# A change to a kernel

A Trainium2 kernel in raw Bass for eight cores. Each change is traced through the code before it is run; then its result is given, and at the end why.

## The inputs

From the reference program:

~~~python
kernel_name = 'mk_vit_tower_d1_tok_img768_r4_cf57db'
~~~

The reference program's inputs, by name, type and shape, before any split over the cores:

~~~text
x: float32 [32, 96, 96, 3]
L0_tok_W: float32 [768, 192]
L0_tok_b: float32 [192]
L0_tok_emb_table: float32 [38, 192]
L0_attn_w_qkv: float32 [576, 192]
L0_attn_w_proj: float32 [192, 192]
L0_attn_b_proj: float32 [192]
L0_ffn_ln1_g: float32 [192]
L0_ffn_ln1_b: float32 [192]
L0_ffn_in_proj_w: float32 [576, 192]
L0_ffn_in_proj_b: float32 [576]
L0_ffn_out_proj_w: float32 [192, 192]
L0_ffn_out_proj_b: float32 [192]
L0_ffn_ln2_g: float32 [192]
L0_ffn_ln2_b: float32 [192]
L0_ffn_router_w: float32 [8, 192]
L0_ffn_router_b: float32 [8]
L0_ffn_w1: float32 [8, 192, 768]
L0_ffn_b1: float32 [8, 768]
L0_ffn_w2: float32 [8, 768, 192]
L0_ffn_b2: float32 [8, 192]
~~~

## The kernel

This version passes the check below. Parts that the changes do not touch are left out, as marked.

~~~python
from contextlib import ExitStack
import numpy as np
import concourse.bass as bass
from concourse import mybir
F32 = mybir.dt.float32
ALU = mybir.AluOpType
ACT = mybir.ActivationFunctionType
AX = mybir.AxisListType
CORES, IMAGES, GRID, PATCH, D = 8, 32, 6, 16, 192
OWN = IMAGES // CORES
OTHERS = IMAGES - OWN
NPATCH = GRID * GRID
TOK = NPATCH + 1
S = TOK + 1
PADS = 64 - TOK
PD = PATCH * PATCH * 3
PC = PD // 128
PIECES = 3
KB = D // 2
OT = 2
PER = OWN // OT
OR = PER * S
XT = 8
XR = OTHERS * NPATCH // XT
TILES = OT + XT
TILE_ROWS = [OR] * OT + [XR] * XT
OWN_COLS = OWN * S
TR = PER * TOK
MC = OWN * TOK
COLS = OWN_COLS + OTHERS * NPATCH
H, DH = 12, 16
HU = 3
NU = H // HU
NG = NU // 2
R = HU * S
UW = 64
UNITS = IMAGES * NU
ITERS = 6
NP = H // 2
HG = H // 4
HP = 128
ALPHA = float(min(np.roots([1.0, 7.0, 15.0, 13.0]).real))
BETA = 7.0 + ALPHA
SHIFT = 13.0 / ALPHA / BETA
STEP = 0.25 * ALPHA * BETA
GROUPS = 4
E, DFF = 8, 768
FC = DFF // 128
EU = E * FC
RING = 12
H_BANKS = 6
FIRST_BLOCK = 8
BLOCKS = [range(0, FIRST_BLOCK)] + [range(j, min(j + H_BANKS, EU)) for j in range(FIRST_BLOCK, EU, H_BANKS)]
KC = D // 64
OUT_ROWS = [slice(0, 32), slice(32, TOK)]
def hidden_bank(j):
    return j % 4 if j < FIRST_BLOCK else (j - FIRST_BLOCK) % H_BANKS
SPREAD = 3
WARM_UP = 7
FILL = {(0, 3): 11, (1, 3): 5, (0, 9): 8, (1, 9): 4, (1, 12): 3}
GELU_FILL = 6
LATE = [(0, 11), (1, 11), (1, 12)]
EPS = 1e-5
SCALE = DH ** -0.5
ROOT = float(np.float32(np.sqrt(PADS)))
BIG = 3.0e38
CHUNK_TILES = 2
CHUNK_IMAGES = CHUNK_TILES * XR // NPATCH
CHUNKS = [(0, OWN, 0, OT)] + [(OWN + i * CHUNK_IMAGES, CHUNK_IMAGES, OT + i * CHUNK_TILES, CHUNK_TILES)
                              for i in range(XT // CHUNK_TILES)]
HALVES = 2
KEY_IMAGES = OWN + 2 * CHUNK_IMAGES
def key_image(img):
    return img if img < OWN else OWN + (img - OWN) % (2 * CHUNK_IMAGES)
HALF_ROWS = [slice(0, 64), slice(64, 128)]
BATCHES = [(0, OWN, g, 0) for g in range(NG)]
# ... lines 77 to 80 left out
def last_batch(chunk):
    return max(b for b, batch in enumerate(BATCHES) if batch[3] == chunk)
BATCH_UNITS = [n * HALVES for _, n, _, _ in BATCHES]
UNIT0 = [sum(BATCH_UNITS[:b]) for b in range(len(BATCHES))]
OWN_UNITS = OWN * NU
PAIRS = len(BATCHES) // NG
SUM_ROWS = 64 + HU * PAIRS
SUM_COLS = max(BATCH_UNITS) * S
C_ID = 0
C_SHIFT = C_ID + 128
C_W = C_SHIFT + S
C_HEAD = C_W + 1
C_ONE = C_HEAD + HU
C_HALF = C_ONE + 128
C_STACK = C_HALF + 1
C_SEL = C_STACK + 64
C_COLS = C_SEL + 64 + HU * (PAIRS - 1)
def build(nc, pat_own, pat_oth, w_tok, pos, b_tok, consts, wqk1, wv1, wproj1, bproj1, wqk2, bq2, bk2, wv2, bv2,
          wproj2, bproj2, affine, affine2, router, b_router, w1, w2, b1, b2, pick, out):
    with ExitStack() as ctx:
        embedding = ExitStack()
        scoring = ExitStack()
        def sb(name, shape, stack=ctx):
            return stack.enter_context(nc.sbuf_tensor(f"{name}_sb", shape, F32))
        def sem(name):
            return ctx.enter_context(nc.semaphore(name))
        def sems(name, n):
            return [sem(f"{name}{i}") for i in range(n)]
# ... lines 109 to 115 left out
        X = [sb(f"x_{s}", [128, NP, S]) for s in range(OWN)]
        V = [sb(f"v_{s}", [128, NP, S]) for s in range(OWN)]
        W = [sb(f"w_{s}", [128, NP, S]) for s in range(OWN)]
        gall = [sb(f"gall_{s}", [128, NP, S]) for s in range(OWN)]
        at = sb("at", [S, OWN, H, S])
# ... lines 121 to 180 left out
        wproj = [sb(f"wproj{l}", [(KB, 128)[l], (NG, HG)[l], D]) for l in range(2)]
        bproj = [sb(f"bproj{l}", [OR, D]) for l in range(2)]
        bq = sb("bq", [128, NG, HU])
        bk = sb("bk", [128, NG])
        bv = sb("bv", [128, HG, OR])
# ... lines 186 to 204 left out
        an = sb("an", [R, OWN, NU, S])
        vs = sb("vs", [S, OWN, D])
        ubd = sb("ubd", [128, OWN, NP, 2 * DH])
# ... lines 208 to 212 left out
        ps = ctx.enter_context(nc.psum_tensor("ps", [128, 8, 512], F32))
        bank = [ps[:, i, :] for i in range(8)]
        emb_bank, qk_bank, tr_bank, sc_bank, cs_bank = bank[0:2], bank[2:4], bank[4], bank[5:7], bank[7]
        at_bank = tr_bank, emb_bank[1]
        U_ORDER = [OWN - 1, *range(OWN - 1)]
        u_bank = [qk_bank[0], qk_bank[1], sc_bank[1], cs_bank]
        inv_bank = [bank[0], bank[1], bank[4], bank[5]]
        spread_max = bank[4][:, 256:512]
        chain_bank = [bank[0:4], bank[4:8]]
        def at2_bank(t, s):
            return chain_bank[t][(0, 3)[s % PER]]
# ... lines 224 to 237 left out
        emb_ps, h_done, xn_done, xt_ps, xt_sb = sem("emb_ps"), sem("h_done"), sem("xn_done"), sem("xt_ps"), sem("xt_sb")
        qk_ps, qk_sb = sem("qk_ps"), sem("qk_sb")
        sc_ps, sub_done, exp_done, rz_done, en_done, cs_ps = (sem("sc_ps"), sem("sub_done"), sem("exp_done"), sem("rz_done"),
                                                              sem("en_done"), sem("cs_ps"))
        an_done, at_ps, at_sb, gram_ps, gram_sb = sem("an_done"), sem("at_ps"), sem("at_sb"), sem("gram_ps"), sem("gram_sb")
        v_ps, v_sb, u_ps, u_sb = sem("v_ps"), sem("v_sb"), sem("u_ps"), sem("u_sb")
# ... lines 244 to 246 left out
        zeroed3 = sem("zeroed3")
        bias_ps, bias_sb = sem("bias_ps"), sem("bias_sb")
# ... lines 249 to 265 left out
        GROUP_PIECES = HALVES + HU
        QK_PIECES = NG * GROUP_PIECES
        class Steps:
            def __init__(self, eng, sem_):
                self.eng, self.sem, self.n = eng, sem_, 0
            def done(self, ins):
                self.n += 1
                ins.then_inc(self.sem, 1)
            def wait(self):
                self.eng.wait_ge(self.sem, self.n)
        def tokens(ap):
            return ap.rearrange("p (s n) -> p s n", n=S)[:, :, 0:TOK]
        def token_cols(t):
            return slice(t * TR, (t + 1) * TR)
        def cols(i):
            return slice(i * OR, (i + 1) * OR) if i < OT else slice(OWN_COLS + (i - OT) * XR, OWN_COLS + (i - OT + 1) * XR)
        def wide(ap, n):
            return ap.unsqueeze(2).to_broadcast([ap.shape[0], ap.shape[1], n])
        def pairs(b):
            return b[0:HP, 0:NP * S].rearrange("p (a n) -> p a n", n=S)
        def images_of(t):
            return range(t * PER, (t + 1) * PER)
        def unit_view(b, n, w=S):
            return b[0:R, 0:n * w].rearrange("p (a n) -> p a n", n=w)
        PE_ORDER = ("E0 E1 E2 T0 W8 E3 T1 Q0 T2 E4 T3 S0 Q1 E5 M0 S1 T4 E6 S2 T5 M1 Q2 E7 M2 S3 T6 E8 S4 T7 M3 "
                    "Q3 E9 S5 T8 M4 S6 T9 M5 Q4 A0 A1 M6 S7 A2 A3 V0 S8 V1 M7 G0 G1 G2 M8 G3").split()
        DVE_ORDER = ("F0 F1 B0 F2 B1 F3 B2 B3 F4 S0 S1 B4 N0 N1 F5 S2 S3 B5 N2 N3 F6 S4 S5 B6 N4 N5 F7 S6 S7 B7 N6 N7 F8 S8 S9 "
                     "B8 N8 N9 F9 S10 S11 B9 N10 N11 S12 S13 A0 N12 N13 S14 S15 N14 N15 S16 S17 N16 N17 G0 G1").split()
        ACT_ORDER = ("T0 T1 Q0 T2 T3 X0 X1 Q1 T4 X2 X3 T5 X4 X5 Q2 T6 X6 X7 T7 X8 X9 Q3 T8 X10 X11 T9 X12 X13 Q4 A0 A1 X14 X15 "
                     "A2 A3 V0 X16 X17 V1").split()
        POOL_ORDER = "R2 R3 R4 C0 N0 N1 R5 N2 N3 R6 N4 N5 R7 N6 N7 R8 N8 N9 R9 N10 N11 N12 N13 N14 N15 N16 N17".split()
        SEQUENCE = [("I", t, k) for k in range(2 * ITERS) for t in range(OT)]
        for k in range(11):
            SEQUENCE += [("C", 0, k), ("C", 1, k)]
        def spread_copy(copy, i):
            n = min(SPREAD, E - i * SPREAD)
            return copy(cb[:, i * SPREAD:i * SPREAD + n, :],
                        spread_bank[i][:, 0:n * MC].rearrange("p (e n) -> p e n", e=n))
        def out_features(copy, t):
            return copy(yt[:, :, t * OR:(t + 1) * OR].rearrange("p c (s n) -> p c s n", n=S)[:, :, :, 0:TOK],
                        y_bank[:, 0:KC * MC].rearrange("p (c s n) -> p c s n", c=KC, n=TOK)[:, :, t * PER:(t + 1) * PER, :])
        def run_sequence(inverse, chain):
            for kind, t, k in SEQUENCE:
                if kind == "I":
                    inverse(t, k)
                else:
                    chain(t, k)
        def run_experts(units, down, chain):
            for n, block_units in enumerate(BLOCKS):
                units(block_units)
                if n == 0:
                    for t, k in LATE:
                        chain(t, k)
                elif down:
                    down(BLOCKS[n - 1])
            if down:
                down(BLOCKS[-1])
        def run(order, steps):
            for step in order:
                steps[step[0]](int(step[1:]))
        @block.sync
        def _(sp):
# ... lines 328 to 343 left out
            for k, (lo, hi) in enumerate([(0, KB), (KB, D)]):
                sp.dma_start(wv[0][k][:, :], wv1[lo:hi, :]).then_inc(attn1_in, 16)
            sp.dma_start(wproj[0][:, :, :], wproj1).then_inc(attn1_in, 16)
            sp.dma_start(bproj[0][:, :], bproj1).then_inc(attn1_in, 16)
            for k, (lo, hi) in enumerate([(0, KB), (KB, D)]):
                sp.dma_start(wqk[1][k][:, :, :], wqk2[lo:hi, :, :]).then_inc(attn2_in, 16)
# ... lines 350 to 356 left out
            for e in range(E):
                sp.dma_start(w1t[:, e, :, :, :], w1[e]).then_inc(w1_in, 16)
            sp.wait_ge(cs_ps, len(BATCHES))
            for e in range(E):
                if e == 0:
# ... lines 362 to 366 left out
            for t in range(OT):
                sp.wait_ge(outs_done, t + 1)
                for rows in OUT_ROWS:
                    sp.dma_start(out[t * PER, rows, :], outs[rows, t, :]).then_inc(out_done, 16)
            sp.wait_ge(out_done, 16 * OWN * len(OUT_ROWS))
        QK1_IN, ATTN1_IN, ATTN2_IN, MOE_IN = 16 * 2, 16 * 4, 16 * 10, 16 * 6
        @block.tensor
        def _(pe):
            mm = nc.tensor.matmul
            def tr(dst, src, n):
                return nc.tensor.transpose(dst, src, ident[0:n, 0:n])
            def keep_busy(free_bank, n):
                for _ in range(n):
                    mm(free_bank[:, 0:128], idle[:, 0:128], idle[:, 0:128], start=True, stop=True)
            def clear(b):
                mm(b[:, 0:NP * S], idle[:, 0:128], idle[:, 0:NP * S], start=True, stop=True)
            pe.wait_ge(idle_ready, 1)
            for b in (0, 1, 4, 5):
                clear(bank[b])
            def embed(i):
                if i > 0:
                    pe.wait_ge(patches_in[i], 16)
                if i >= 2:
                    pe.wait_ge(h_done, i - 1)
                m = TILE_ROWS[i]
                for k in range(PC):
                    if i == 0 and k % (PC // PIECES) == 0:
                        pe.wait_ge(tok_in[k // (PC // PIECES)], 32)
                    src = pt_own[:, i, k, :] if i < OT else pt_oth[:, i - OT, k, :]
                    last = mm(emb_bank[i % 2][0:m, 0:D], src, wtok[:, k, :], start=(k == 0), stop=(k == PC - 1))
                last.then_inc(emb_ps, 1)
            def turn(i):
                if i == 0:
                    pe.wait_ge(consts_in, 16)
                pe.wait_ge(xn_done, i + 1)
                if i >= 1:
                    pe.wait_ge(xt_sb, i)
                m = TILE_ROWS[i]
                tr(tr_bank[0:KB, 0:m], xn[0:m, i % 2, 0:KB], m)
                tr(tr_bank[0:KB, 128:128 + m], xn[0:m, i % 2, KB:D], m).then_inc(xt_ps, 1)
            def qk(chunk):
                first, n, t0, nt_ = CHUNKS[chunk]
                cs = slice(cols(t0).start, cols(t0 + nt_ - 1).stop)
                width = cs.stop - cs.start
                if chunk == 0:
                    pe.wait_ge(qk1_in, QK1_IN)
                pe.wait_ge(xt_sb, t0 + nt_)
                for g in range(NG):
                    if chunk >= 1:
                        pe.wait_ge(qk_sb, (chunk - 1) * QK_PIECES + (g + 1) * GROUP_PIECES)
                    for kind in range(2):
                        dst = qk_bank[g][:, kind * width:(kind + 1) * width]
                        mm(dst, wqk[0][0][:, 2 * g + kind, :], xt[:, 0, cs], start=True, stop=False)
                        last = mm(dst, wqk[0][1][:, 2 * g + kind, :], xt[:, 1, cs], start=False, stop=True)
                    last.then_inc(qk_ps, 1)
            def scores(pair):
                for g in range(NG):
                    b = 2 * pair + g
                    img, n, _, chunk = BATCHES[b]
                    pe.wait_ge(qk_sb, QK_PIECES * chunk + GROUP_PIECES * (g + 1))
                    if b == 2:
                        pe.wait_ge(cls_done, 2 * NG)
                    if b >= 2:
                        pe.wait_ge(sub_done, b - 1)
                    for i in range(n):
                        c = i * HALVES * S
                        last = mm(sc_bank[g][0:R, c:c + HALVES * S], qm[:, g, img + i, :, :].rearrange("p h n -> p (h n)"),
                                  kt[:, g, key_image(img + i), :, :].rearrange("p k n -> p (k n)"), start=True, stop=True)
                    last.then_inc(sc_ps, 1)
            def sums(pair):
                pe.wait_ge(en_done, NG * (pair + 1))
                for g, rows in enumerate(HALF_ROWS):
                    b = NG * pair + g
                    n = BATCH_UNITS[b]
                    mm(cs_bank[rows, 0:n * S], sel[pair], ex[:, UNIT0[b]:UNIT0[b] + n, :].rearrange("p u n -> p (u n)"),
                       start=(pair == 0), stop=(pair == PAIRS - 1)).then_inc(cs_ps, 1)
            def own_at(s):
                pe.wait_ge(an_done, 2)
                if s == 0:
                    pe.wait_ge(xt_sb, TILES)
                    pe.wait_ge(h_done, TILES)
                elif s >= 2:
                    pe.wait_ge(at_sb, s - 1)
                for t in range(NU):
                    last = tr(at_bank[s % 2][0:S, t * R:(t + 1) * R], an[:, s, t, :], R)
                last.then_inc(at_ps, 1)
            def own_v(half):
                if half == 0:
                    pe.wait_ge(attn1_in, ATTN1_IN)
                    pe.wait_ge(qk_sb, QK_PIECES * len(CHUNKS))
                for i in range(PER):
                    s = half * PER + i
                    dst = qk_bank[half][0:S, i * D:(i + 1) * D]
                    tok = slice(s * S, (s + 1) * S)
                    mm(dst, xt[:, 0, tok], wv[0][0][:, :], start=True, stop=False)
                    last = mm(dst, xt[:, 1, tok], wv[0][1][:, :], start=False, stop=True)
                last.then_inc(v_ps, 1)
            def own_gram(s):
                pe.wait_ge(at_sb, s + 1)
                if s == 0:
                    clear(emb_bank[0])
                if s == 1:
                    pe.wait_ge(at_sb, OWN)
                    clear(emb_bank[1])
                if s >= 2:
                    pe.wait_ge(gram_sb, s - 1)
                for h in range(H):
                    p, rows = h // 2, slice(h % 2 * 64, h % 2 * 64 + S)
                    last = mm(emb_bank[s % 2][rows, p * S:(p + 1) * S], at[:, s, h, :], at[:, s, h, :], start=True, stop=True)
                last.then_inc(gram_ps, 1)
            def own_u(i):
                s = U_ORDER[i]
                if i == 0:
                    pe.wait_ge(v_sb, OT)
                for h in range(H):
                    p, rows = h // 2, slice(h % 2 * 64, h % 2 * 64 + S)
                    last = mm(u_bank[i][rows, p * DH:(p + 1) * DH], at[:, s, h, :], vs[:, s, h * DH:(h + 1) * DH],
                              start=True, stop=True)
                last.then_inc(u_ps, 1)
            run(PE_ORDER, {"W": lambda n: keep_busy(cs_bank, n), "E": embed, "T": turn, "Q": qk, "S": scores, "M": sums, "A": own_at, "G": own_gram, "V": own_v})
            pe.wait_ge(at_sb, OWN)
            clear(inv_bank[2])
            pe.wait_ge(sub_done, len(BATCHES))
            clear(inv_bank[3])
            pe.wait_ge(diag_done, 2)
            mm(spread_max[:, 0:2 * R], ones[0:R, :], diag[:, :, :].rearrange("p a n -> p (a n)"), start=True, stop=True)\
                .then_inc(spread_ps, 1)
            for i in range(OWN):
                own_u(i)
            def taken(sem_, n):
                pe.wait_ge(sem_, n)
                pe.sem_inc(sem_, -n)
            def products(s, left, right, seen=None):
                for h in range(H):
                    p, half, rows = h // 2, HALF_ROWS[h % 2], slice(h % 2 * 64, h % 2 * 64 + S)
                    last = mm(inv_bank[s][rows, p * S:(p + 1) * S], left[half, p, :], right[half, p, :], start=True, stop=True)
                    if h == 0 and seen:
                        last.then_inc(seen, 1)
                last.then_inc(half_ps[s], 1)
            def square(s):
                taken(x_done[s], 1)
                products(s, X[s], X[s], x_seen[s])
            def multiply(s):
                taken(vw_done[s], 2)
                products(s, V[s], W[s])
            def project(src, l, t, dst):
                n = (NG, HG)[l]
                for g in range(n):
                    last = mm(dst, src[:, t, g, :], wproj[l][:, g, :], start=(g == 0), stop=(g == n - 1))
                return last
            def features(t, dst):
                tr(dst[0:KB, 0:OR], xn2[:, t, 0:KB], OR)
                return tr(dst[0:KB, OR:2 * OR], xn2[:, t, KB:D], OR)
            def values2(t, i):
                tok = slice((t * PER + i) * S, (t * PER + i + 1) * S)
                dst = chain_bank[t][1][0:S, i * D:(i + 1) * D]
                mm(dst, x2[0][:, tok], wv[1][0][:, :], start=True, stop=False)
                mm(dst, x2[1][:, tok], wv[1][1][:, :], start=False, stop=True).then_inc(v2_ps[t], 1)
            def chain(t, k):
                C = chain_bank[t]
                tok = slice(t * OR, (t + 1) * OR)
                images = range(t * PER, (t + 1) * PER)
                if k == 0 and t == 0:
                    pe.wait_ge(u_sb, 2 * OWN)
                    pe.wait_ge(attn2_in, ATTN2_IN)
                    for g in range(HG):
                        last = mm(bank[2][0:OR, 0:D], bv[:, g, :], wproj[1][:, g, :], start=(g == 0), stop=(g == HG - 1))
                    last.then_inc(bias_ps, 1)
                if k == 0:
                    pe.wait_ge(u_sb, 2 * OWN)
                    for s in images:
                        pe.wait_ge(x_done[s], 1)
# ... lines 539 to 550 left out
                if k == 4:
                    pe.wait_ge(x2_sb, 2 * (t + 1))
                    if t == 0:
                        pe.wait_ge(attn2_in, ATTN2_IN)
                    for g in range(NG):
                        if t == g == 0:
                            pe.wait_ge(bias_sb, 1)
                        for kind in range(2):
                            dst = C[2 + g][:, kind * OR:(kind + 1) * OR]
# ... lines 560 to 581 left out
                if k == 7:
                    pe.wait_ge(v2_sb, t + 1)
                    pe.wait_ge(at2_sb, PER * (t + 1))
                    if t == 0:
                        pe.wait_ge(v2_end, 1)
# ... lines 587 to 655 left out
            def busy_chain(t, k):
                keep_busy(y_bank if k > 9 else bank[3], FILL.get((t, k), 0))
                chain(t, k)
# ... lines 659 to 667 left out
        def _(act):
            def copy(dst, src, scale=1.0):
                return nc.scalar.activation(dst, src, ACT.Copy, scale=scale)
            def turned(i):
                act.wait_ge(xt_ps, i + 1)
                m = TILE_ROWS[i]
                copy(xt[:, :, cols(i)], tr_bank[0:KB, 0:256].rearrange("p (k n) -> p k n", k=2)[:, :, 0:m]).then_inc(xt_sb, 1)
            def qk(chunk):
                first, n, _, _ = CHUNKS[chunk]
                toks = (0, S) if chunk == 0 else (1, TOK)
# ... lines 678 to 683 left out
                for g in range(NG):
                    act.wait_ge(qk_ps, chunk * NG + g + 1)
                    keys, queries = [qk_bank[g][:, i * width:(i + 1) * width].rearrange("p (b n) -> p b n", b=n) for i in range(2)]
                    for half, rows in enumerate(HALF_ROWS):
                        place = key_image(first)
                        copy(kt[rows, g, place:place + n, half, toks[0]:toks[1]], keys[rows]).then_inc(qk_sb, 1)
                    for h in range(HU):
                        copy(qm[:, g, first:first + n, h, toks[0]:toks[1]], queries, head[h]).then_inc(qk_sb, 1)
            def exp(b):
                act.wait_ge(sub_done, b + 1)
                part = ex[:, UNIT0[b]:UNIT0[b] + BATCH_UNITS[b], :]
                nc.scalar.activation(part, part, ACT.Exp, scale=SCALE).then_inc(exp_done, 1)
            def own_at(s):
                act.wait_ge(at_ps, s + 1)
                copy(at[:, s, :, :], at_bank[s % 2][0:S, 0:H * S].rearrange("p (h n) -> p h n", n=S)).then_inc(at_sb, 1)
            def own_v(half):
                act.wait_ge(v_ps, half + 1)
                copy(vs[:, half * PER:(half + 1) * PER, :],
                     qk_bank[half][0:S, 0:PER * D].rearrange("p (s n) -> p s n", s=PER)).then_inc(v_sb, 1)
            run(ACT_ORDER, {"T": turned, "Q": qk, "X": exp, "A": own_at, "V": own_v})
            def inverse(t, k):
                if t == k == 0:
                    act.wait_ge(cinv_done, 1)
                    act.wait_ge(gram_sb, OWN)
                    for s in (1, 3):
                        copy(X[s][0:HP, :, :], gall[s][0:HP, :, :], cinv[0:HP, :]).then_inc(x_done[s], 1)
                if k % 2 == 1:
                    for s in images_of(t):
                        act.wait_ge(half_ps[s], k + 1)
                        copy(X[s][0:HP, :, :], pairs(inv_bank[s]), STEP).then_inc(x_done[s], 1)
            def affine_out(dst, src, c, done):
                nc.scalar.activation(dst, src, ACT.Identity, bias=aff[:, c + 1:c + 2], scale=aff[:, c:c + 1]).then_inc(done, 1)
            def chain(t, k):
                C = chain_bank[t]
                tok = slice(t * OR, (t + 1) * OR)
                images = slice(t * PER, (t + 1) * PER)
                if k == 0:
                    act.wait_ge(nt_ps, t + 1)
                    copy(nt[:, t, :, :], C[0][0:KB, 0:NG * OR].rearrange("p (g n) -> p g n", g=NG)).then_inc(nt_sb, 1)
                if k == 3:
                    act.wait_ge(x2_ps, t + 1)
# ... lines 725 to 742 left out
                if k == 6:
                    act.wait_ge(v2_ps[t], PER)
                    copy(v2[:, images, 0:D], C[1][0:S, 0:PER * D].rearrange("p (s n) -> p s n", s=PER)).then_inc(v2_sb, 1)
                    for i in range(PER):
                        act.wait_ge(at2_ps, PER * t + i + 1)
                        copy(at[0:TOK, t * PER + i, :, :], at2_bank(t, i)[0:TOK, 0:H * S].rearrange("p (h n) -> p h n", n=S))\
                            .then_inc(at2_sb, 1)
                if k == 7:
                    act.wait_ge(ot_ps, t + 1)
                    copy(ot[:, t, :, :], C[2][:, 0:HG * OR].rearrange("p (g n) -> p g n", g=HG)).then_inc(ot_sb, 1)
                if k == 9:
                    act.wait_ge(xm_ps, t + 1)
# ... lines 755 to 772 left out
            def gelu(units):
                for j in units:
                    e, f = j // FC, j % FC
                    act.wait_ge(h_ps, j + 1)
                    if j >= RING:
                        act.wait_ge(down_done, j - RING + 1)
                    nc.scalar.activation(ht[:, j % RING, :], h_bank[hidden_bank(j)][:, 0:MC], ACT.Gelu, bias=b1t[:, e, f:f + 1])\
                        .then_inc(gelu_done, 1)
# ... lines 781 to 793 left out
        def _(dve):
            VE = nc.vector
            st = Steps(dve, dve_step)
            def front(i):
# ... lines 798 to 803 left out
                if i >= OT + 2:
                    dve.wait_ge(xn_done, i - 1)
                VE.tensor_tensor(h, emb_bank[i % 2][0:m, 0:D], posb[0:m, pattern, :], ALU.add).then_inc(h_done, 1)
                dve.wait_ge(h_done, i + 1)
                st.done(VE.bn_stats(stats[0:m, i % 2, :], h))
                st.wait()
                VE.bn_aggr(mv[0:m, i % 2, :], stats[0:m, i % 2, :]).then_inc(var_done, 1)
            def back(i):
                m, p = TILE_ROWS[i], i % 2
                h = hown[:, i, :] if i < OT else hx[:, p, :]
                dve.wait_ge(rstd_done, i + 1)
                if i >= 2:
                    dve.wait_ge(xt_ps, i - 1)
                VE.tensor_scalar(xn[0:m, p, :], h, mv[0:m, p, 0:1], rstd[0:m, p:p + 1], ALU.subtract, ALU.mult).then_inc(xn_done, 1)
            def shift(b):
                n, u0 = BATCH_UNITS[b], UNIT0[b]
                src = unit_view(sc_bank[b % 2], n)
                dve.wait_ge(sc_ps, b + 1)
                st.done(VE.tensor_reduce(mx[:, u0:u0 + n], src, axis=AX.X, op=ALU.max))
                st.wait()
                VE.tensor_tensor(ex[:, u0:u0 + n, :], src, wide(mx[:, u0:u0 + n], S), ALU.subtract).then_inc(sub_done, 1)
            def norm(b):
                n, u0 = BATCH_UNITS[b], UNIT0[b]
                us = slice(u0, u0 + n)
                dve.wait_ge(exp_done, b + 1)
                st.done(VE.tensor_reduce(zs[:, us], ex[:, us, :], axis=AX.X, op=ALU.add))
                st.wait()
                st.done(VE.scalar_tensor_tensor(zr[:, us], ex[:, us, S - 1], float(PADS - 1), zs[:, us], ALU.mult, ALU.add))
                st.wait()
                VE.reciprocal(rz[:, us], zr[:, us]).then_inc(rz_done, 1)
                dve.wait_ge(rz_done, b + 1)
                st.done(VE.tensor_tensor(rowsum[:, us], zr[:, us], rz[:, us], ALU.mult))
            def own_a(_):
                dve.wait_ge(consts_in, 16)
                for g in range(NG):
                    dve.wait_ge(en_done, g + 1)
                    units = ex[:, UNIT0[g]:UNIT0[g] + BATCH_UNITS[g], :].rearrange("p (s k) n -> p s k n", k=HALVES)
                    st.done(VE.tensor_scalar(an[:, :, g * HALVES:(g + 1) * HALVES, :], units, wcol, None, ALU.mult))
                st.wait()
                for g in range(NG):
                    pad = an[:, :, g * HALVES:(g + 1) * HALVES, S - 1]
                    VE.tensor_scalar(pad, pad, ROOT, None, ALU.mult).then_inc(an_done, 1)
            def own_g(s):
                dve.wait_ge(gram_ps, s + 1)
                VE.tensor_copy(gall[s][0:HP, :, :], pairs(emb_bank[s % 2])).then_inc(gram_sb, 1)
            def own_u(i):
                s = U_ORDER[i]
                if i == 0:
                    dve.wait_ge(zeroed3, 1)
                dve.wait_ge(u_ps, i + 1)
                for h in range(2):
                    rows = slice(h * 64, h * 64 + S)
                    VE.tensor_copy(ubd[rows, s, :, h * DH:(h + 1) * DH],
                                   u_bank[i][rows, 0:NP * DH].rearrange("p (a n) -> p a n", n=DH)).then_inc(u_sb, 1)
            VE.memset(idle[:, :], 0.0).then_inc(idle_ready, 1)
            st.done(VE.memset(red[:, :], 0.0))
            run(DVE_ORDER, {"F": front, "B": back, "S": shift, "N": norm, "A": own_a, "G": own_g})
            st.wait()
            st.done(VE.tensor_reduce(red[:, 0:1], rowsum[:, :], axis=AX.X, op=ALU.max))
            st.wait()
            VE.tensor_scalar(diag[:, 0, :], ident[0:R, 0:R], red[:, 0:1], None, ALU.mult).then_inc(diag_done, 1)
            dve.wait_ge(cs_ps, len(BATCHES))
            st.done(VE.tensor_reduce(red[0:SUM_ROWS, 1:2], cs_bank[0:SUM_ROWS, 0:SUM_COLS], axis=AX.X, op=ALU.max))
            st.wait()
            VE.tensor_scalar(diag[:, 1, :], ident[0:R, 0:R], red[:, 1:2], None, ALU.mult).then_inc(diag_done, 1)
            for s in range(2, OWN):
                own_g(s)
            dve.wait_ge(spread_ps, 1)
            st.done(VE.tensor_reduce(fin[:, 0:2], spread_max[:, 0:2 * R].rearrange("p (a n) -> p a n", n=R), axis=AX.X, op=ALU.max))
            st.wait()
# ... lines 874 to 879 left out
            def inverse(t, k):
                n = k // 2
                if t == k == 0:
                    for s in (0, 2):
                        VE.tensor_scalar(X[s][0:HP, :, :], gall[s][0:HP, :, :], cinv[0:HP, :], None, ALU.mult).then_inc(x_done[s], 1)
                    own_u(0)
                if k % 2 == 0:
                    for s in images_of(t):
                        dve.wait_ge(half_ps[s], k + 1)
                        VE.scalar_tensor_tensor(W[s][0:HP, :, :], pairs(inv_bank[s]), 1.0 / ALPHA, X[s][0:HP, :, :],
                                                ALU.mult, ALU.add).then_inc(vw_done[s], 1)
                        dve.wait_ge(r_done[s], n + 1)
                        VE.scalar_tensor_tensor(V[s][0:HP, :, :], pairs(inv_bank[s]), -1.0 / BETA, V[s][0:HP, :, :],
                                                ALU.mult, ALU.add).then_inc(vw_done[s], 1)
                if t == 0 and k < OWN - 1:
                    own_u(k + 1)
            def moments(t, src, after_, count):
                dve.wait_ge(after_, count)
                st.done(VE.bn_stats(stat2[:, t, :], src))
                st.wait()
                VE.bn_aggr(mv2[:, t, :], stat2[:, t, :]).then_inc(var2_done[t], 1)
            def normalize(t, dst, src, rs, rs_done, nth, done):
                dve.wait_ge(rs_done, nth)
                VE.tensor_scalar(dst, src, mv2[:, t, 0:1], rs[:, t:t + 1], ALU.subtract, ALU.mult).then_inc(done, 1)
            def chain(t, k):
                C = chain_bank[t]
                tok = slice(t * OR, (t + 1) * OR)
                images = slice(t * PER, (t + 1) * PER)
                if k == 1 and t == 0:
                    dve.wait_ge(bias_ps, 1)
                    VE.tensor_tensor(bproj[1][:, :], bproj[1][:, :], bank[2][0:OR, 0:D], ALU.add).then_inc(bias_sb, 1)
                if k == 1:
                    dve.wait_ge(hown_b, OT)
                    dve.wait_ge(proj_ps, t + 1)
                    VE.tensor_tensor(h2[:, t, :], hown[:, t, :], C[1][0:OR, 0:D], ALU.add).then_inc(h2_done, 1)
                    moments(t, h2[:, t, :], h2_done, t + 1)
                if k == 2:
                    normalize(t, xn2[:, t, :], h2[:, t, :], rs2, rstd2_done[t], 1, xn2_done)
                    normalize(t, u[:, t, :], h2[:, t, :], rsu, rstdu_done[t], 1, u_done)
                if k == 4:
# ... lines 920 to 924 left out
                    for half, rows in enumerate(HALF_ROWS):
                        VE.tensor_scalar(kt2[rows, 1, images, half, :], keys[rows], bk[rows, 1:2], None, ALU.add).then_inc(qk2_sb1, 1)
                    for h in range(HU):
                        VE.tensor_scalar(qm2[:, 1, images, h, :], queries, head[h], bq[:, 1, h:h + 1], ALU.mult, ALU.add)\
# ... lines 929 to 949 left out
                if k == 8:
                    dve.wait_ge(ub_done, t + 1)
                    dve.wait_ge(mix_ps, t + 1)
                    VE.tensor_tensor(xp[:, t, :], ub[:, t, :], C[0][0:OR, 0:D], ALU.add).then_inc(xp_done, 1)
                    moments(t, xp[:, t, :], xp_done, t + 1)
                if k == 9:
# ... lines 956 to 983 left out
            def weigh(units):
                if units.start == 0:
                    dve.wait_ge(cb_sb0, 2)
                    dve.wait_ge(cb_sb1, 1)
                for j in units:
                    dve.wait_ge(gelu_done, j + 1)
                    VE.tensor_tensor(ht[:, j % RING, :], ht[:, j % RING, :], cb[:, j // FC, :], ALU.mult).then_inc(hc_done, 1)
# ... lines 991 to 999 left out
        def _(pool):
            G = nc.gpsimd
            def inv_sqrt(dst, ve, var, nth, var_done, veps_done, rstd_done, factor=None, eps=EPS):
                pool.wait_ge(var_done, nth)
                if factor:
                    G.tensor_scalar(ve, var, factor, eps, ALU.mult, ALU.add).then_inc(veps_done, 1)
                else:
                    G.tensor_scalar(ve, var, eps, None, ALU.add).then_inc(veps_done, 1)
                pool.wait_ge(veps_done, nth)
                G.tensor_tensor(dst, ve, minus_half[0:dst.shape[0], :], ALU.pow).then_inc(rstd_done, 1)
            def tile(i):
                m, p = TILE_ROWS[i], i % 2
                inv_sqrt(rstd[0:m, p:p + 1], veps[0:m, p:p + 1], mv[0:m, p, 1:2], i + 1, var_done, veps_done, rstd_done)
            def softmax(b):
                us = slice(UNIT0[b], UNIT0[b] + BATCH_UNITS[b])
                pool.wait_ge(rz_done, b + 1)
                G.tensor_tensor(ex[:, us, :], ex[:, us, :], wide(rz[:, us], S), ALU.mult).then_inc(en_done, 1)
            def class_token(_):
                pool.wait_ge(qk_sb, QK_PIECES)
                for g in range(NG):
                    G.tensor_copy(qm[:, g, OWN:, :, 0], qm[:, g, 0, :, 0].unsqueeze(1).to_broadcast([128, OTHERS, HU]))\
                        .then_inc(cls_done, 1)
                    G.tensor_copy(kt[:, g, OWN:, :, 0], kt[:, g, 0, :, 0].unsqueeze(1).to_broadcast([128, KEY_IMAGES - OWN, HALVES])).then_inc(cls_done, 1)
# ... lines 1023 to 1034 left out
            run(POOL_ORDER, {"R": tile, "C": class_token, "N": softmax})
# ... lines 1036 to 1039 left out
            def inverse(t, k):
                if k % 2 == 0:
                    for s in images_of(t):
                        pool.wait_ge(x_seen[s], k // 2 + 1)
                        G.tensor_tensor(V[s][0:HP, :, :], X[s][0:HP, :, :], shift_eye.unsqueeze(1).to_broadcast([HP, NP, S]), ALU.add)\
                            .then_inc(r_done[s], 1)
# ... lines 1046 to 1064 left out
def core_images(c):
    return [(c * OWN + i) % IMAGES for i in range(IMAGES)]
def kernel(**inputs):
# ... lines 1068 to 1072 left out
    def by_feature(rows):
        return rows.reshape(rows.shape[0], PC, 128).transpose(2, 1, 0)
# ... lines 1075 to 1087 left out
    consts[:, C_STACK:C_STACK + 64] = np.tile(np.eye(64, dtype=f), (2, 1))
# ... lines 1089 to 1091 left out
        rows = slice(h * S, (h + 1) * S)
# ... lines 1093 to 1099 left out
    UF = HU * DH
    def qk_columns(w):
        o = np.zeros((w.shape[1], 2 * NG, 128), f)
        for g in range(NG):
            for kind in range(2):
                for half in range(2):
                    r0 = (1 - kind) * D + (2 * g + half) * UF
                    o[:, 2 * g + kind, half * 64:half * 64 + UF] = w[r0:r0 + UF].T
        return o
    def qk_layout(w):
        return qk_columns(w)
    def v_dense(w):
        return w[2 * D:].T
    def proj_dense(w):
        return w.T.reshape(NG, KB, D).transpose(1, 0, 2)
    def by_head(rows):
        o = np.zeros((4, 32, HG, rows.shape[1]), f)
        o[:, 0:DH] = rows.reshape(HG, 4, DH, rows.shape[1]).transpose(1, 2, 0, 3)
        return o.reshape(128, HG, rows.shape[1])
# ... lines 1119 to 1128 left out
    for n, name in enumerate(("g", "b")):
# ... lines 1130 to 1132 left out
        for c in range(KC):
            affine2[:, 2 * c + n] = np.tile(v2[c * 64:(c + 1) * 64], 2)
# ... lines 1135 to 1137 left out
    shared = {
        "w_tok": a["L0_tok_W"].reshape(PC, 128, D).transpose(1, 0, 2), "pos": pos, "b_tok": b_tok, "consts": consts,
        "wqk1": qk_layout(wq), "wv1": v_dense(wq), "wproj1": proj_dense(a["L0_attn_w_proj"]),
        "bproj1": np.tile(a["L0_attn_b_proj"], (OR, 1)),
        "wqk2": qk_layout(wi), "bq2": bq2, "bk2": bk2, "wv2": v_dense(wi),
        "bv2": by_head(np.tile(bi[2 * D:, None], (1, OR))),
        "wproj2": by_head(a["L0_ffn_out_proj_w"].T), "bproj2": np.tile(a["L0_ffn_out_proj_b"], (OR, 1)), "affine": affine,
        "affine2": affine2, "router": a["L0_ffn_router_w"].T.reshape(KC, 64, E).transpose(1, 0, 2), "b_router": np.tile(a["L0_ffn_router_b"], (OR, 1)),
# ... lines 1146 to 1160 left out
    aps = {k: nc.dram_tensor(k, v.shape, F32, kind="ExternalInput").ap() for k, v in in_maps[0].items()}
    out = nc.dram_tensor("out", (OWN, TOK, D), F32, kind="ExternalOutput").ap()
# ... lines 1163 to 1166 left out
~~~

## The check

Each version is built for the chip and then run in the instruction-level simulator with its race detector on. The run must end, and the outputs must be finite and agree with the reference within bounds. A version can fail by a data race, a semaphore race, a deadlock, NaN or inf, wrong values, a read of memory that it has not written, or a refusal by the build. The simulator fills memory that was never written with NaN and refuses most reads of bytes that still belong to an earlier tile.

## Change 1, to the kernel above

~~~diff
--- before.py
+++ after.py
@@ -213,10 +213,9 @@
         ps = ctx.enter_context(nc.psum_tensor("ps", [128, 8, 512], F32))
         bank = [ps[:, i, :] for i in range(8)]
         emb_bank, qk_bank, tr_bank, sc_bank, cs_bank = bank[0:2], bank[2:4], bank[4], bank[5:7], bank[7]
-        at_bank = tr_bank, emb_bank[1]
-        U_ORDER = [OWN - 1, *range(OWN - 1)]
-        u_bank = [qk_bank[0], qk_bank[1], sc_bank[1], cs_bank]
-        inv_bank = [bank[0], bank[1], bank[4], bank[5]]
+        at_bank = [tr_bank, emb_bank[1], tr_bank, tr_bank]
+        u_bank = [sc_bank[0], sc_bank[1], qk_bank[1], cs_bank]
+        inv_bank = [bank[0], bank[1], bank[4], qk_bank[0]]
         spread_max = bank[4][:, 256:512]
         chain_bank = [bank[0:4], bank[4:8]]
         def at2_bank(t, s):
@@ -287,12 +286,12 @@
             return range(t * PER, (t + 1) * PER)
         def unit_view(b, n, w=S):
             return b[0:R, 0:n * w].rearrange("p (a n) -> p a n", n=w)
-        PE_ORDER = ("E0 E1 E2 T0 W8 E3 T1 Q0 T2 E4 T3 S0 Q1 E5 M0 S1 T4 E6 S2 T5 M1 Q2 E7 M2 S3 T6 E8 S4 T7 M3 "
-                    "Q3 E9 S5 T8 M4 S6 T9 M5 Q4 A0 A1 M6 S7 A2 A3 V0 S8 V1 M7 G0 G1 G2 M8 G3").split()
+        PE_ORDER = ("E0 E1 E2 T0 W8 E3 T1 Q0 T2 E4 T3 S0 Q1 E5 S1 T4 E6 S2 T5 M0 Q2 M1 E7 S3 T6 E8 S4 T7 M2 "
+                    "Q3 M3 E9 S5 T8 S6 T9 M4 Q4 C0 C1 C2 A0 A1 M5 S7 A2 S8 G0 G1 C3 V0 A3 V1 M6 M7 G2 G3 U0 U1 U2 M8").split()
         DVE_ORDER = ("F0 F1 B0 F2 B1 F3 B2 B3 F4 S0 S1 B4 N0 N1 F5 S2 S3 B5 N2 N3 F6 S4 S5 B6 N4 N5 F7 S6 S7 B7 N6 N7 F8 S8 S9 "
-                     "B8 N8 N9 F9 S10 S11 B9 N10 N11 S12 S13 A0 N12 N13 S14 S15 N14 N15 S16 S17 N16 N17 G0 G1").split()
-        ACT_ORDER = ("T0 T1 Q0 T2 T3 X0 X1 Q1 T4 X2 X3 T5 X4 X5 Q2 T6 X6 X7 T7 X8 X9 Q3 T8 X10 X11 T9 X12 X13 Q4 A0 A1 X14 X15 "
-                     "A2 A3 V0 X16 X17 V1").split()
+                     "B8 N8 N9 F9 S10 S11 B9 N10 S12 S13 N11 A0 N12 N13 S14 S15 N14 S16 S17 G0 G1 N15 N16 N17").split()
+        ACT_ORDER = ("T0 T1 Q0 T2 T3 X0 X1 Q1 T4 X2 X3 T5 X4 X5 Q2 T6 X6 X7 T7 X8 X9 Q3 T8 X10 X11 T9 X12 X13 Q4 A0 X14 A1 "
+                     "X15 X16 A2 X17 V0 A3 V1 U0 U1 U2").split()
         POOL_ORDER = "R2 R3 R4 C0 N0 N1 R5 N2 N3 R6 N4 N5 R7 N6 N7 R8 N8 N9 R9 N10 N11 N12 N13 N14 N15 N16 N17".split()
         SEQUENCE = [("I", t, k) for k in range(2 * ITERS) for t in range(OT)]
         for k in range(11):
@@ -381,8 +380,7 @@
             def clear(b):
                 mm(b[:, 0:NP * S], idle[:, 0:128], idle[:, 0:NP * S], start=True, stop=True)
             pe.wait_ge(idle_ready, 1)
-            for b in (0, 1, 4, 5):
-                clear(bank[b])
+            clear(bank[0])
             def embed(i):
                 if i > 0:
                     pe.wait_ge(patches_in[i], 16)
@@ -440,20 +438,24 @@
                     n = BATCH_UNITS[b]
                     mm(cs_bank[rows, 0:n * S], sel[pair], ex[:, UNIT0[b]:UNIT0[b] + n, :].rearrange("p u n -> p (u n)"),
                        start=(pair == 0), stop=(pair == PAIRS - 1)).then_inc(cs_ps, 1)
+            def clear_inverse(s):
+                if s == 0:
+                    pe.wait_ge(h_done, TILES)
+                if s == 2:
+                    pe.wait_ge(xt_sb, TILES)
+                if s == 3:
+                    pe.wait_ge(qk_sb, QK_PIECES * len(CHUNKS))
+                clear(inv_bank[s])
             def own_at(s):
                 pe.wait_ge(an_done, 2)
-                if s == 0:
-                    pe.wait_ge(xt_sb, TILES)
-                    pe.wait_ge(h_done, TILES)
-                elif s >= 2:
-                    pe.wait_ge(at_sb, s - 1)
+                if s >= 2:
+                    pe.wait_ge(at_sb, s if s == OWN - 1 else 1)
                 for t in range(NU):
-                    last = tr(at_bank[s % 2][0:S, t * R:(t + 1) * R], an[:, s, t, :], R)
+                    last = tr(at_bank[s][0:S, t * R:(t + 1) * R], an[:, s, t, :], R)
                 last.then_inc(at_ps, 1)
             def own_v(half):
                 if half == 0:
                     pe.wait_ge(attn1_in, ATTN1_IN)
-                    pe.wait_ge(qk_sb, QK_PIECES * len(CHUNKS))
                 for i in range(PER):
                     s = half * PER + i
                     dst = qk_bank[half][0:S, i * D:(i + 1) * D]
@@ -463,36 +465,28 @@
                 last.then_inc(v_ps, 1)
             def own_gram(s):
                 pe.wait_ge(at_sb, s + 1)
-                if s == 0:
-                    clear(emb_bank[0])
-                if s == 1:
-                    pe.wait_ge(at_sb, OWN)
-                    clear(emb_bank[1])
                 if s >= 2:
                     pe.wait_ge(gram_sb, s - 1)
                 for h in range(H):
                     p, rows = h // 2, slice(h % 2 * 64, h % 2 * 64 + S)
                     last = mm(emb_bank[s % 2][rows, p * S:(p + 1) * S], at[:, s, h, :], at[:, s, h, :], start=True, stop=True)
                 last.then_inc(gram_ps, 1)
-            def own_u(i):
-                s = U_ORDER[i]
-                if i == 0:
-                    pe.wait_ge(v_sb, OT)
+            def own_u(s):
+                if s < 2:
+                    pe.wait_ge(sub_done, len(BATCHES) - 1 + s)
+                if s % PER == 0:
+                    pe.wait_ge(v_sb, s // PER + 1)
                 for h in range(H):
                     p, rows = h // 2, slice(h % 2 * 64, h % 2 * 64 + S)
-                    last = mm(u_bank[i][rows, p * DH:(p + 1) * DH], at[:, s, h, :], vs[:, s, h * DH:(h + 1) * DH],
+                    last = mm(u_bank[s][rows, p * DH:(p + 1) * DH], at[:, s, h, :], vs[:, s, h * DH:(h + 1) * DH],
                               start=True, stop=True)
                 last.then_inc(u_ps, 1)
-            run(PE_ORDER, {"W": lambda n: keep_busy(cs_bank, n), "E": embed, "T": turn, "Q": qk, "S": scores, "M": sums, "A": own_at, "G": own_gram, "V": own_v})
-            pe.wait_ge(at_sb, OWN)
-            clear(inv_bank[2])
-            pe.wait_ge(sub_done, len(BATCHES))
-            clear(inv_bank[3])
+            run(PE_ORDER, {"W": lambda n: keep_busy(cs_bank, n), "E": embed, "T": turn, "Q": qk, "S": scores, "M": sums, "A": own_at, "G": own_gram, "V": own_v,
+                           "C": clear_inverse, "U": own_u})
             pe.wait_ge(diag_done, 2)
             mm(spread_max[:, 0:2 * R], ones[0:R, :], diag[:, :, :].rearrange("p a n -> p (a n)"), start=True, stop=True)\
                 .then_inc(spread_ps, 1)
-            for i in range(OWN):
-                own_u(i)
+            own_u(OWN - 1)
             def taken(sem_, n):
                 pe.wait_ge(sem_, n)
                 pe.sem_inc(sem_, -n)
@@ -530,7 +524,7 @@
                     pe.wait_ge(u_sb, 2 * OWN)
                     pe.wait_ge(attn2_in, ATTN2_IN)
                     for g in range(HG):
-                        last = mm(bank[2][0:OR, 0:D], bv[:, g, :], wproj[1][:, g, :], start=(g == 0), stop=(g == HG - 1))
+                        last = mm(bank[3][0:OR, 0:D], bv[:, g, :], wproj[1][:, g, :], start=(g == 0), stop=(g == HG - 1))
                     last.then_inc(bias_ps, 1)
                 if k == 0:
                     pe.wait_ge(u_sb, 2 * OWN)
@@ -553,7 +547,7 @@
                     if t == 0:
                         pe.wait_ge(attn2_in, ATTN2_IN)
                     for g in range(NG):
-                        if t == g == 0:
+                        if t == 0 and g == 1:
                             pe.wait_ge(bias_sb, 1)
                         for kind in range(2):
                             dst = C[2 + g][:, kind * OR:(kind + 1) * OR]
@@ -695,12 +689,20 @@
                 nc.scalar.activation(part, part, ACT.Exp, scale=SCALE).then_inc(exp_done, 1)
             def own_at(s):
                 act.wait_ge(at_ps, s + 1)
-                copy(at[:, s, :, :], at_bank[s % 2][0:S, 0:H * S].rearrange("p (h n) -> p h n", n=S)).then_inc(at_sb, 1)
+                copy(at[:, s, :, :], at_bank[s][0:S, 0:H * S].rearrange("p (h n) -> p h n", n=S)).then_inc(at_sb, 1)
             def own_v(half):
                 act.wait_ge(v_ps, half + 1)
                 copy(vs[:, half * PER:(half + 1) * PER, :],
                      qk_bank[half][0:S, 0:PER * D].rearrange("p (s n) -> p s n", s=PER)).then_inc(v_sb, 1)
-            run(ACT_ORDER, {"T": turned, "Q": qk, "X": exp, "A": own_at, "V": own_v})
+            def own_u(s):
+                if s == 0:
+                    act.wait_ge(zeroed3, 1)
+                act.wait_ge(u_ps, s + 1)
+                for h in range(2):
+                    rows = slice(h * 64, h * 64 + S)
+                    copy(ubd[rows, s, :, h * DH:(h + 1) * DH],
+                         u_bank[s][rows, 0:NP * DH].rearrange("p (a n) -> p a n", n=DH)).then_inc(u_sb, 1)
+            run(ACT_ORDER, {"T": turned, "Q": qk, "X": exp, "A": own_at, "V": own_v, "U": own_u})
             def inverse(t, k):
                 if t == k == 0:
                     act.wait_ge(cinv_done, 1)
@@ -846,15 +848,13 @@
             def own_g(s):
                 dve.wait_ge(gram_ps, s + 1)
                 VE.tensor_copy(gall[s][0:HP, :, :], pairs(emb_bank[s % 2])).then_inc(gram_sb, 1)
-            def own_u(i):
-                s = U_ORDER[i]
-                if i == 0:
-                    dve.wait_ge(zeroed3, 1)
-                dve.wait_ge(u_ps, i + 1)
+            def own_u(s):
+                dve.wait_ge(zeroed3, 1)
+                dve.wait_ge(u_ps, s + 1)
                 for h in range(2):
                     rows = slice(h * 64, h * 64 + S)
                     VE.tensor_copy(ubd[rows, s, :, h * DH:(h + 1) * DH],
-                                   u_bank[i][rows, 0:NP * DH].rearrange("p (a n) -> p a n", n=DH)).then_inc(u_sb, 1)
+                                   u_bank[s][rows, 0:NP * DH].rearrange("p (a n) -> p a n", n=DH)).then_inc(u_sb, 1)
             VE.memset(idle[:, :], 0.0).then_inc(idle_ready, 1)
             st.done(VE.memset(red[:, :], 0.0))
             run(DVE_ORDER, {"F": front, "B": back, "S": shift, "N": norm, "A": own_a, "G": own_g})
@@ -862,12 +862,12 @@
             st.done(VE.tensor_reduce(red[:, 0:1], rowsum[:, :], axis=AX.X, op=ALU.max))
             st.wait()
             VE.tensor_scalar(diag[:, 0, :], ident[0:R, 0:R], red[:, 0:1], None, ALU.mult).then_inc(diag_done, 1)
+            for s in range(2, OWN):
+                own_g(s)
             dve.wait_ge(cs_ps, len(BATCHES))
             st.done(VE.tensor_reduce(red[0:SUM_ROWS, 1:2], cs_bank[0:SUM_ROWS, 0:SUM_COLS], axis=AX.X, op=ALU.max))
             st.wait()
             VE.tensor_scalar(diag[:, 1, :], ident[0:R, 0:R], red[:, 1:2], None, ALU.mult).then_inc(diag_done, 1)
-            for s in range(2, OWN):
-                own_g(s)
             dve.wait_ge(spread_ps, 1)
             st.done(VE.tensor_reduce(fin[:, 0:2], spread_max[:, 0:2 * R].rearrange("p (a n) -> p a n", n=R), axis=AX.X, op=ALU.max))
             st.wait()
@@ -882,7 +882,7 @@
                 if t == k == 0:
                     for s in (0, 2):
                         VE.tensor_scalar(X[s][0:HP, :, :], gall[s][0:HP, :, :], cinv[0:HP, :], None, ALU.mult).then_inc(x_done[s], 1)
-                    own_u(0)
+                    own_u(OWN - 1)
                 if k % 2 == 0:
                     for s in images_of(t):
                         dve.wait_ge(half_ps[s], k + 1)
@@ -891,8 +891,6 @@
                         dve.wait_ge(r_done[s], n + 1)
                         VE.scalar_tensor_tensor(V[s][0:HP, :, :], pairs(inv_bank[s]), -1.0 / BETA, V[s][0:HP, :, :],
                                                 ALU.mult, ALU.add).then_inc(vw_done[s], 1)
-                if t == 0 and k < OWN - 1:
-                    own_u(k + 1)
             def moments(t, src, after_, count):
                 dve.wait_ge(after_, count)
                 st.done(VE.bn_stats(stat2[:, t, :], src))
@@ -907,7 +905,7 @@
                 images = slice(t * PER, (t + 1) * PER)
                 if k == 1 and t == 0:
                     dve.wait_ge(bias_ps, 1)
-                    VE.tensor_tensor(bproj[1][:, :], bproj[1][:, :], bank[2][0:OR, 0:D], ALU.add).then_inc(bias_sb, 1)
+                    VE.tensor_tensor(bproj[1][:, :], bproj[1][:, :], bank[3][0:OR, 0:D], ALU.add).then_inc(bias_sb, 1)
                 if k == 1:
                     dve.wait_ge(hown_b, OT)
                     dve.wait_ge(proj_ps, t + 1)
~~~

### Trace

1. Diff hunks, in order.
 - Banks: `at_bank` becomes banks 4,1,4,4; `u_bank` 5,6,3,7; `inv_bank` 0,1,4,2. `U_ORDER` goes.
 - Orders: PE gains C0..C3 and U0..U2 and moves its M, A, G and V steps. DVE moves N11 and N14..N17 around S and G. ACT gains U0..U2.
 - The start-up clears of banks 1, 4 and 5 go; bank 0 stays.
 - `clear_inverse` is new. `own_at`, `own_v`, `own_gram` and `own_u` on PE change waits (`at_sb`, `xt_sb`, `h_done`, `qk_sb`, `sub_done`, `v_sb`).
 - The bias matmul moves from bank 2 to bank 3, and the `bias_sb` wait moves from g=0 to g=1 at k=4.
 - ACT gets `own_u` for images 0..2. DVE keeps image 3, runs G2 and G3 before the `cs_ps` wait, and reads the bias in bank 3.

2. Do the clears still put zeros where `pairs` reads all 128 rows? Gram and product matmuls write rows 0:38 and 64:102, columns 0:228. C0 and C1 clear banks 0 and 1 after `h_done` 10, so after the last embedding read. C2 clears bank 4 after `xt_sb` 10. C3 clears bank 2 after all of `qk_sb`. Later A steps write only rows 0:38 of banks 4 and 1, and V0 only rows 0:38 of bank 2. Gap rows 38:64 and 102:128 stay zero in every inverse bank, and the cleared G banks 0 and 1 are the same banks.

3. Are reused transpose banks safe? A0 takes bank 4, A1 bank 1. A2 waits `at_sb` 1, so bank 4 was copied. A3 waits `at_sb` 3, after A2's copy. G1 waits `at_sb` 2 before overwriting bank 1; G2 waits `gram_sb` 1 and G3 `gram_sb` 2. The spread matmul uses bank 4 columns 256:512 after G3 waited `at_sb` 4. These orders hold.

4. Are V and U ordered? V0 and V1 write banks 2 and 3 after C3's `qk_sb` wait. U0 writes bank 5 after `sub_done` 17, which includes batch 16, the last in bank 5. U1 writes bank 6 after 18. U2 writes bank 3 after `v_sb` 2, when V1 is copied. U3 writes bank 7 after `diag_done` 2, past DVE's read of `cs_bank`. Products for image 3 in bank 2 come after `v_sb` 2 too.

5. Can the new orders deadlock?
 - First trips: M0 needs `en_done` 2 and sits after T5; N0 and N1 precede F5. M1 needs N3, which precedes F6, while E7 needs only F5. M2 needs N5, before B6, while T7 needs B7.
 - Middle: M3 needs N7, before F8. M4 needs N9, before F9. A0 needs `an_done`, set after S13; S6 on PE is earlier. M5 needs N11, before DVE A0. S7 needs `sub_done` 13 and 14, both done.
 - End: S8 needs S14 and S15, which need S7. ACT X14, A1, X15 and X16 need S14..S16; PE reaches S8 with only A2 (`at_sb` 1) between. DVE G0 and G1 need PE G0 and G1, which need A0 and A1 on ACT, ahead of X15 and X16. M6 needs N13, M7 needs N15, M8 needs N17, all reachable. A3 needs ACT A2 after X16, reachable. DVE G2 and G3 need PE G2 and G3, which precede M8 on PE. No cycle in the printed queues.

6. ACT `own_u`: the copy from PSUM to SBUF is legal. It waits `zeroed3` and `u_ps`; totals are 6 increments from ACT and 2 from DVE, so `u_sb` still reaches 8 = `2 * OWN`. DVE waits `u_ps` 4 for image 3. The place of the `zeroed3` increment is left out; its wait is retained on DVE and new on ACT.

7. Does bank 2, now image 3's inverse bank, collide with chain 0, which owns banks 0..3? C(0,0) uses bank 0 and bank 3 in printed and implied lines. C(1,0) waits `x_done` for images 2 and 3 before any C(0,1), so a later use of bank 2 follows ACT's final read. The bias in bank 3 comes after `u_sb` 8, so U2's copy is complete.

8. Who else touches bank 3 between the bias matmul and the DVE read? DVE does `dve.wait_ge(bias_ps, 1)` and then reads `bank[3][0:OR, 0:D]` at chain (0,1), incrementing `bias_sb`. OR is 76, so rows 0:76, columns 0:192. PE's only printed `bias_sb` wait is at k=4, t=0, g=1. But `busy_chain` runs `keep_busy(y_bank if k > 9 else bank[3], FILL.get((t, k), 0))` before `chain(t, k)`, and `FILL` has `(0, 3): 11`. These eleven matmuls write `bank[3][:, 0:128]`, all 128 partitions, before chain (0,3) and long before k=4. With the bias in bank 2 the filler never met it; now it does.

9. Is there any other order from DVE's bias read to that filler? PE goes C(0,0) bias, C(1,0), C(0,1), C(1,1), k=2, then the filler. Its printed waits there are `u_sb`, `attn2_in` and `x_done`, all possible before DVE reads the bias. ACT's `nt_sb` follows `nt_ps` alone, also independent of that read. A wait on `xn2_done` would order it, since normalize follows the bias add on DVE, but the features step feeds ACT's `x2_ps` at k=3 and the filler stands ahead of chain (0,3). PE's lines for k=0 to 3 are partly left out, and so is the call of `busy_chain`; no printed line closes the gap. The filler at (1,3) comes after chain (0,3), so it is less exposed.

10. What would follow? The filler writes zeros over the bias while DVE's read is unordered with it. DVE usually reaches the bias add early in time, so values may well be right. The Trainium skill's PSUM page treats a TensorE write and a VectorE read of one bank and quadrant at once as a collision, so a semaphore must separate them. In-order PE issue says nothing about DVE.

11. Weighing: queue order, clears, transpose banks and U banks hold. The one fault is the eleven filler matmuls on bank 3 at (0,3) against DVE's read of the moved bias, with `bias_sb` waited only at k=4. It depends on the left-out k=1 and k=2 lines having no DVE wait, which their purpose suggests. The forecast is a data race on PSUM bank 3.

Verdict before the run: it fails with a data race (chance of passing: 30 in 100).

### Result

The version failed with a data race.

~~~text
PsumBankConflict: PSUM bank conflict (core 0): PE WRITE(ps) and the earlier DVE READ(ps) both use PSUM bank 3, partitions 0-31, and nothing orders them: the earlier instruction is DVE instruction #220 and engine PE is only synchronized with DVE instructions through #219.
Prior Instruction I-2144 : DVE TensorTensor wait:S[bias_ps]>=1 out=[dt.float32@bproj1_sb_set:[[192, 76], [1, 192]]] in=[dt.float32@bproj1_sb_set:[[192, 76], [1, 192]], dt.float32@ps_set+1536:[[4096, 76], [1, 192]]] op=AluOpType.add  update:S[bias_sb]++1
Current Instruction I-743 :  PE Matmult out=[dt.float32@ps_set+1536:[[4096, 128], [1, 128]]] in=[dt.float32@idle_sb_set:[[256, 128], [1, 128]], dt.float32@idle_sb_set:[[256, 128], [1, 128]]] start_tensor_calc=True stop_tensor_calc=True tile_size=(128, 128) tile_position=(0, 0) 
~~~

## Trying a fix

Step 8 found it: PE I-743 is a filler of `FILL[(0, 3)]` on bank 3, and DVE instruction #220, I-2144, is the `bproj[1]` bias read. PE is synchronized only through #219. The filler itself needs a `bias_sb` wait; `k == 4` is too late.

~~~diff
--- before.py
+++ after.py
@@ -649,4 +649,6 @@
                     multiply(s)
             def busy_chain(t, k):
+                if t == 0 and k == 3:
+                    pe.wait_ge(bias_sb, 1)
                 keep_busy(y_bank if k > 9 else bank[3], FILL.get((t, k), 0))
                 chain(t, k)
~~~

The wait counts the increment attached to DVE's read, so all eleven fillers follow it. That read needs only `bias_ps` and DVE work ahead of chain (0, 1), none of which waits for PE at step 3, so no cycle is expected. `bias_sb` still reaches 1 and the later wait stays satisfied. The bias remains clear of image 3's bank 2. The remaining risk is another bank reuse in left-out chain lines that this first race hid. Chance of passing: 88 in 100.

The patched version passed the check.

The pass confirms that waiting for `bias_sb` before the (0, 3) filler closes the reported race and brings no deadlock; the patched version was not run on a chip. It cures the fault and keeps the whole change. The filler gives up its freedom to overlap DVE's bias add. The same wait covers the (1, 3) filler by PE's order and leaves the one at k=4 redundant. That the lines calling `busy_chain`, which are left out, reach this filler was inferred.

## Why change 1 failed

The rule, from the message and the Trainium skill's PSUM page: two engines on one bank and quadrant need an order. In the passing kernel the filler already used bank 3, but the bias sat in bank 2, whose next printed chain writer, k=4 g=0, waited on `bias_sb`.

A chip is exposed as well: such an overlap raises `PSUM_COLLISION` and can return wrong data. Whether the two accesses would meet in time there was not tried.

The trace in hindsight. Step 8 decided it. Step 9 rested on left-out k=0 to 3 lines and a guess about where `xn2_done` is waited; the message settles that no wait ahead of the filler covers the read. Step 1 is false in "moves N11 and N14..N17": N14 stays between S15 and S16, and only N15 to N17 of those move. Step 5 is false in "M2 needs N5, before B6": N5 follows B6 and stands before F7, which harms nothing because T7, ahead of M2 on PE, needs B7, which comes later still. The failing run left the absence of a deadlock unproven; the patched version, which leaves the queue orders alone, passed.

To carry over. When a PSUM result moves to another bank, list every later writer of the new bank, dummy filler matmuls included, and check that a wait, on the reader's semaphore or on something that follows the read, orders the first of them after it, and not just the next real matmul.
